# A change to a kernel

A Trainium2 kernel in raw Bass. Each change is traced through the code before it is run; then its result is given, and at the end why.

## The inputs

From the reference program:

~~~python
kernel_name = 'mk_adaln_d2_jaxref_r8_6cb7f1'
~~~

The reference program's inputs, by name, type and shape:

~~~text
L0_attn_x: float32 [8, 1024, 128]
L0_attn_time_decay: float32 [128]
L0_attn_time_first: float32 [128]
L0_attn_time_mix_k: float32 [128]
L0_attn_time_mix_v: float32 [128]
L0_attn_time_mix_r: float32 [128]
L0_attn_Wk: float32 [128, 128]
L0_attn_Wv: float32 [128, 128]
L0_attn_Wr: float32 [128, 128]
L0_attn_Wo: float32 [128, 128]
L0_ffn_centroids: float32 [8, 128]
L0_ffn_w1: float32 [8, 128, 512]
L0_ffn_b1: float32 [8, 512]
L0_ffn_w2: float32 [8, 512, 128]
L0_ffn_b2: float32 [8, 128]
L0_ffn_gamma: float32 [8, 128]
L0_ffn_beta: float32 [8, 128]
L0_c: float32 [8, 128]
L0_wmod: float32 [128, 768]
L1_attn_Wq: float32 [3, 128, 128]
L1_attn_bq: float32 [3, 128]
L1_attn_Wk: float32 [3, 128, 128]
L1_attn_bk: float32 [3, 128]
L1_attn_Wv: float32 [3, 128, 128]
L1_attn_bv: float32 [3, 128]
L1_attn_Wo: float32 [3, 128, 128]
L1_attn_bo: float32 [3, 128]
L1_attn_omega: float32 [3, 8, 4]
L1_attn_ln1_g: float32 [3, 128]
L1_attn_ln1_b: float32 [3, 128]
L1_attn_ln2_g: float32 [3, 128]
L1_attn_ln2_b: float32 [3, 128]
L1_attn_W1: float32 [3, 128, 512]
L1_attn_bf1: float32 [3, 512]
L1_attn_W2: float32 [3, 512, 128]
L1_attn_bf2: float32 [3, 128]
L1_ffn_tile_sigs: float32 [8, 32]
L1_ffn_W: float32 [8, 128, 128]
L1_ffn_b: float32 [8, 128]
L1_c: float32 [8, 128]
L1_wmod: float32 [128, 768]
~~~

## The kernel

This version passes the check below. Parts that the changes do not touch are left out, as marked.

~~~python
from contextlib import ExitStack
import numpy as np
import concourse.bass as bass
from concourse import mybir
F32 = mybir.dt.float32
BF16 = mybir.dt.bfloat16
I32 = mybir.dt.int32
U32 = mybir.dt.uint32
ALU = mybir.AluOpType
ACT = mybir.ActivationFunctionType
AX = mybir.AxisListType.X
P = 128
NB, SEQ, D = 8, 1024, 128
CPB = SEQ // P
NCHUNK = NB * CPB
GC = 4
G = GC * P
GROUPS = NCHUNK // GC
HALVES = CPB // GC
PAIRS = NB // 2
E, FF = 8, 512
# ... lines 22 to 24 left out
L, HEADS, DH, M = 3, 16, 8, 8
# ... lines 26 to 33 left out
TQ = 8
TABLE = TILES
BLOCKS_OF = [len(range(q, TILES, TQ)) for q in range(TQ)]
NULLS = TABLE - NCHUNK
REGION = (NCHUNK + 1) * P
RING = 16
QUARTERS = NCHUNK // RING
PT, DPOS = 8, 32
# ... lines 42 to 49 left out
for _name, _n in (("ident", P), ("ones", P), ("before", P), ("half", P), ("sign", P), ("own_head", GW), ("causal", SUB),
                  ("mask_a", HQ), ("mask_b", HQ), ("rank8", E), ("tile_start", TABLE), ("number", NCHUNK), ("spare_number", E + NULLS), ("region", E), ("channel", 1), ("minus_half", CPB), ("minus_one", CPB), ("eps", CPB)):
# ... lines 52 to 54 left out
def constants():
# ... lines 56 to 77 left out
    put("spare_number", (NCHUNK + np.arange(E + NULLS)[None, :]) * P + p)
# ... lines 79 to 91 left out
    def begin(self, step, before=0):
# ... lines 93 to 106 left out
    def sb(self, name, shape, dt=F32):
        return self.ctx.enter_context(self.nc.sbuf_tensor(name, shape, dt))
    def sem(self, name):
        return self.ctx.enter_context(self.nc.semaphore(name))
def modulation(k, block, row, batch):
    return k.mod[:, block, :, :].rearrange("p r b -> p (r b)")[:, bass.ds(batch + row * NB, 1)]
# ... lines 113 to 116 left out
def row_of(ap, n=GC):
    return ap.unsqueeze(1).to_broadcast([P, n, D])
def setup(nc, k, ins):
    with ExitStack() as ctx:
# ... lines 121 to 144 left out
        rows = [(0, GA, k.ga0), (0, GB, k.gb0), (1, CA, k.ca1), (1, SA, k.sa1), (1, GA, k.ga1), (1, GB, k.gb1)]
# ... lines 146 to 153 left out
        with nc.Block() as block:
# ... lines 155 to 169 left out
            def _(act):
# ... lines 171 to 176 left out
                for b in range(PAIRS):
                    for at in (b, NB - 1 - b):
                        act.dma_start(k.x[:, at * CPB:(at + 1) * CPB, :],
                                      ins["L0_attn_x"][at].rearrange("(c p) d -> p c d", p=P)).then_inc(x_loaded, 16)
# ... lines 181 to 239 left out
            def _(pe):
# ... lines 241 to 243 left out
                for i in range(2):
                    for r in range(6):
                        at = (i * 6 + r) * NB
                        last = nc.tensor.matmul(k.ps[3][:, at:at + NB], wmod[i][:, r * D:(r + 1) * D], silu[:, i, :], start=True, stop=True)
# ... lines 248 to 330 left out
def mixer(nc, k, ins):
    with ExitStack() as ctx:
# ... lines 333 to 370 left out
        class Group:
            def __init__(self, s, n):
                it, self.half = divmod(n, HALVES)
# ... lines 374 to 376 left out
                self.count, self.turn = n * 2 + s, it * 2 + s
        UNITS = PAIRS * HALVES
# ... lines 379 to 382 left out
        with nc.Block() as block:
# ... lines 384 to 387 left out
            def _(dve):
# ... lines 389 to 412 left out
                def totals(g):
                    s = g.s
                    dve.wait_ge(den_ready, g.count + 1)
                    for state in (aa[s], bb[s]):
                        if g.half == HALVES - 1:
# ... lines 418 to 581 left out
                                            cst(k, "ones").rearrange("p (b a d) -> p b a d", a=HQ, b=HQ), ALU.mult)
                for l in range(L):
                    nc.gpsimd.tensor_tensor(k.omega[:, l, :].rearrange("p (g m) -> p g m", m=M // 2),
                                            k.omega_rep[:, l, :].unsqueeze(1).to_broadcast([P, 2 * HEADS, M // 2]),
                                            cst(k, "sign").rearrange("p (g m) -> p g m", m=M // 2), ALU.mult)
            @block.tensor
            def _(pe):
                def transposed(g):
                    pe.wait_ge(xn_ready, g.count + 1)
                    if g.n > 1:
                        pe.wait_ge(x_done, g.count - 3)
                    for c in range(GC):
                        last = nc.tensor.transpose(bank(g.s, A)[:, c * P:(c + 1) * P], xn[g.s][:, c, :], cst(k, "ident"))
                    last.then_inc(xT_ready, 1)
                def project(g, i):
                    nc.tensor.matmul(bank(g.s, K + i)[:], k.mixed[:, 0, i, :], hT[g.s][:, 1:1 + G], start=True, stop=False)
                    return nc.tensor.matmul(bank(g.s, K + i)[:], k.mixed[:, 1, i, :], hT[g.s][:, 0:G], start=False, stop=True)
                def projections(pair):
                    for g in pair:
                        pe.wait_ge(hT_ready, g.count + 1)
                        if g.n:
                            pe.wait_ge(diff_ready, g.count - 1)
                        project(g, 0).then_inc(key_ready, 1)
                    for g in pair:
                        if g.n:
                            pe.wait_ge(scans_done, g.count - 1)
                        project(g, 1)
                        project(g, 2).then_inc(value_ready, 1)
                def output(g):
                    pe.wait_ge(wo_ready, g.turn + 1)
                    if g.n:
                        pe.wait_ge(x_done, g.count - 1)
                    pe.wait_ge(rw_ready, g.count + 1)
                    for c in range(GC):
                        last = nc.tensor.matmul(bank(g.s, A)[:, c * D:(c + 1) * D], rw[g.s][:, c * P:(c + 1) * P], wo[g.s][:], start=True, stop=True)
                    last.then_inc(out_ready, 1)
                picked = k.choice[:].rearrange("p c t -> p (c t)")
                nc.tensor.matmul(bank(1, R)[:, 0:CPB * PT], cst(k, "before"), picked, start=True, stop=True)
                nc.tensor.matmul(bank(1, R)[:, CPB * PT:2 * CPB * PT], cst(k, "ones"), picked, start=True, stop=True).then_inc(order_counts, 1)
                for g in first:
                    transposed(g)
                pe.wait_ge(order_taken, 1)
                projections(first)
                for _, now, then in units:
                    if then:
                        for g in then:
                            transposed(g)
                        projections(then)
                    for g in now:
                        output(g)
def experts(nc, k):
    with ExitStack() as ctx:
        m = Mem(nc, ctx)
        two = range(2)
        each = lambda name, shape, n=2, dt=F32: [m.sb(f"ex_{name}{i}", shape, dt) for i in range(n)]
        PLAIN = D + 2
        ROW = PLAIN + D
        ALPHA, NUMBER = D, D + 1
        SPARE = E + NULLS
        feats = m.sb("ex_feats", [P, NCHUNK, D])
        xn, fT = each("xn", [P, GC, D]), each("fT", [P, G])
        stats = m.sb("ex_stats", [P, CPB, 6])
# ... lines 644 to 650 stand in the diff
        posf = m.sb("ex_posf", [P, CPB])
        runs = m.sb("ex_runs", [P, E, CPB + 1])
        resets = m.sb("ex_resets", [P, E, CPB + 1])
        past_all = m.sb("ex_past", [P, TABLE * E])
        reached = past_all[:, 0:E * NCHUNK].rearrange("p (e n) -> p e n", n=NCHUNK)
        counted, ntile, padded, last_row = (m.sb(f"ex_{n}", [P, E]) for n in ("counted", "ntile", "padded", "last_row"))
        tile_e, tile_w, tile_row = (m.sb(f"ex_{n}", [P, TABLE]) for n in ("tile_e", "tile_w", "tile_row"))
        tile_at = m.sb("ex_tile_at", [P, 2, TABLE], I32)
        spare_at = m.sb("ex_spare_at", [P, E], I32)
        AT_E, AT_ROW = range(2)
        y_all = m.sb("ex_y", [P, TQ * D])
        xs = [rows[0][:, q, :] for q in range(TQ)]
        yb = [y_all[:, q * D:(q + 1) * D] for q in range(TQ)]
        place = each("place", [P, 1], TQ, U32)
        xsT = each("xsT", [P, P])
        past, before = (t[:, 0:TABLE * E].rearrange("p (t e) -> p t e", e=E) for t in (past_all, y_all))
        w1 = [t[:] for t in fT]
        hidT = [t[:] for t in xn]
        sorted_x = nc.dram_tensor("sorted_x", [E * REGION + NULLS * P, ROW], F32).ap()
        token_y = k.token_y = nc.dram_tensor("token_y", [(NCHUNK + SPARE) * P, D], F32).ap()
        s_ = lambda name: m.sem("ex_" + name)
        (spare_set, null_stored, stats_ready, rstd_ready, xn_ready, xT_ready, fT_ready, back_ready, feats_ready, amax_ready,
         ea_ready, onehot_ready, counts_ready, pos_ready, number_ready, fstats_ready, frstd_ready, rows_ready, tiles_ready, padded_stored) = (
            s_(n) for n in ("spare_set", "null_stored", "stats_ready", "rstd_ready", "xn_ready", "xT_ready", "fT_ready", "back_ready", "feats_ready",
                            "amax_ready", "ea_ready", "onehot_ready", "counts_ready", "pos_ready", "number_ready", "fstats_ready",
                            "frstd_ready", "rows_ready", "tiles_ready", "padded_stored"))
# ... lines 677 to 683 stand in the diff
        bank = lambda s, i: k.ps[4 * s + i]
        A, B, C, N = range(4)
        by_chunk = lambda ap: ap.rearrange("p (c e) -> p c e", e=E)
        x_at = lambda c: k.x[:, bass.ds(c, 1), :].squeeze(1)
        real = lambda b: 0 <= b < NB
        reused = lambda b: (scattered[b % 2], 16 * CPB * (b // 2))
        PIECE = 24
        class Experts:
            def __init__(self, eng, name):
                self.eng, self.known = eng, []
                self.regs = [[eng.alloc_register(f"ex_{name}{i}_{j}") for j in range(PIECE)] for i in two]
            def __getitem__(self, n):
                if n == len(self.known):
                    regs = self.regs[n // PIECE % 2][:min(PIECE, TILES - n)]
                    self.eng.load(regs, tile_at[0:1, AT_E, n:n + len(regs)])
                    self.known += [self.eng.snap(r, min_val=0, max_val=E - 1) for r in regs]
                return self.known[n]
        TURNS = range(-2, NB)
        with nc.Block() as block:
            @block.vector
            def _(dve):
                st = Steps(dve, vec_route, 0)
                each_expert = lambda t: t[:].unsqueeze(2).to_broadcast([P, CPB, E])
                def input_statistics(b):
                    statistics(nc, lambda c: x_at(b * CPB + c), stats, mv[b % 2], CPB).then_inc(stats_ready, 1)
                def input_shift(b):
                    dve.wait_ge(rstd_ready, b + 1)
                    nc.vector.scalar_tensor_tensor(shift[b % 2][:], mv[b % 2][:, :, 0], -1.0, rstd[b % 2][:], ALU.mult, ALU.mult).then_inc(shift_ready, 1)
                def feature_statistics(b):
                    dve.wait_ge(feats_ready, b * 2 + 2)
                    statistics(nc, lambda c: feats[:, b * CPB + c, :], fstats, fmv, CPB).then_inc(fstats_ready, 1)
                def feature_shift(b):
                    dve.wait_ge(frstd_ready, b + 1)
                    nc.vector.scalar_tensor_tensor(fshift[:], fmv[:, :, 0], -1.0, frstd[:], ALU.mult, ALU.mult).then_inc(fshift_ready, 1)
                def gates(b):
                    dve.wait_ge(ea_ready, b + 1)
                    if b >= 2:
                        dve.wait_ge(*reused(b))
                    st.done(nc.vector.tensor_scalar(alpha[:], alpha[:], 1.0, None, ALU.add))
                    nc.vector.reciprocal(rows[b % 2][:, :, ALPHA], alpha[:])
                    nc.vector.tensor_copy(rows[b % 2][:, :, NUMBER], cst(k, "number")[:, b * CPB:(b + 1) * CPB]).then_inc(number_ready, 1)
                def gate_rows(b):
                    if b >= 2:
                        dve.wait_ge(*reused(b))
                    nc.vector.tensor_copy(rows[b % 2][:, :, PLAIN:ROW], row_of(k.gb0[:, b, :], CPB)).then_inc(gates_placed, 1)
                def choices(b):
                    dve.wait_ge(back_ready, b * 2 + 2)
                    for s in two:
                        st.mark(nc.vector.tensor_copy(aff[:, s * GC:(s + 1) * GC, :], by_chunk(bank(s, C)[:, 0:GC * E])))
                    st.wait()
                    nc.vector.tensor_reduce(amax[:], aff[:], AX, ALU.max).then_inc(amax_ready, 1)
                    dve.wait_ge(amax_ready, b + 1)
                    st.done(nc.vector.tensor_tensor(ranked[:], aff[:], each_expert(amax), ALU.is_ge))
                    st.done(nc.vector.tensor_tensor(ranked[:], ranked[:], cst(k, "rank8").unsqueeze(1).to_broadcast([P, CPB, E]), ALU.mult))
                    st.done(nc.vector.tensor_reduce(vmax[:], ranked[:], AX, ALU.max))
                    nc.vector.tensor_tensor(onehot[:], ranked[:], each_expert(vmax), ALU.is_equal).then_inc(onehot_ready, 1)
                def places(b):
                    st.mark(nc.vector.tensor_copy(runs[:, :, 0], runs[:, :, CPB]))
                    dve.wait_ge(counts_ready, b + 1)
                    st.wait()
                    st.done(nc.vector.tensor_copy(runs[:, :, 1:1 + CPB], bank(1, N)[:, 0:CPB * E].rearrange("p (c e) -> p e c", e=E)))
                    whole = lambda t: t[:].rearrange("p e c -> p (e c)")
# ... lines 746 to 754 left out
                nc.vector.memset(spare[:, :, 0:NUMBER], 0.0)
                nc.vector.tensor_copy(spare[:, :, NUMBER], cst(k, "spare_number")).then_inc(spare_set, 1)
                nc.vector.memset(resets[:], 1.0).then_inc(spare_set, 1)
                dve.wait_ge(spare_set, 2)
                nc.vector.memset(resets[:, :, 0:1], 0.0)
                nc.vector.tensor_copy(runs[:, :, CPB], cst(k, "region")).then_inc(spare_set, 1)
                dve.wait_ge(spare_set, 3)
                for b in TURNS:
                    if real(b + 2):
                        input_shift(b + 2)
                    if real(b + 3):
                        input_statistics(b + 3)
                    if real(b):
                        feature_shift(b)
                        gates(b)
                        gate_rows(b)
                    if real(b + 1):
                        choices(b + 1)
                        feature_statistics(b + 1)
                        places(b + 1)
                st = Steps(dve, vec_tiles, 0)
                st.done(nc.vector.tensor_tensor(counted[:], runs[:, :, CPB], cst(k, "region"), ALU.subtract))
                st.done(nc.vector.tensor_tensor(reached, counted[:].unsqueeze(2).to_broadcast([P, E, NCHUNK]),
                                                cst(k, "tile_start")[:, 0:NCHUNK].unsqueeze(1).to_broadcast([P, E, NCHUNK]), ALU.is_gt))
                st.done(nc.vector.tensor_reduce(ntile[:], reached, AX, ALU.add))
                st.done(nc.vector.tensor_scalar(padded[:], ntile[:], float(P), None, ALU.mult))
                st.done(nc.vector.tensor_tensor_scan(last_row[:], cst(k, "ones")[:, 0:E], padded[:], 0.0, ALU.mult, ALU.add))
                nc.vector.tensor_copy(spare_at[:], runs[:, :, CPB]).then_inc(pos_ready, 1)
                st.done(nc.vector.tensor_tensor(past, cst(k, "tile_start").unsqueeze(2).to_broadcast([P, TABLE, E]),
                                                last_row[:].unsqueeze(1).to_broadcast([P, TABLE, E]), ALU.is_ge))
                st.mark(nc.vector.tensor_tensor(before, past, padded[:].unsqueeze(1).to_broadcast([P, TABLE, E]), ALU.mult))
                st.done(nc.vector.tensor_reduce(tile_e[:], past, AX, ALU.add))
                st.mark(nc.vector.tensor_reduce(tile_row[:], before, AX, ALU.add))
                st.mark(nc.vector.tensor_scalar(tile_w[:], tile_e[:], float(E - 1), None, ALU.min))
                st.done(nc.vector.tensor_scalar(tile_e[:], tile_e[:], float(REGION), None, ALU.mult))
                st.mark(nc.vector.tensor_copy(tile_at[:, AT_E, :], tile_w[:]))
                st.done(nc.vector.tensor_tensor(tile_e[:], tile_e[:], cst(k, "tile_start"), ALU.add))
                nc.vector.tensor_tensor(tile_at[:, AT_ROW, :], tile_e[:], tile_row[:], ALU.subtract).then_inc(tiles_ready, 1)
                dve.wait_ge(tiles_ready, 1)
                st.wait()
                def weights(e, i):
                    nc.vector.tensor_copy(w1[i], k.ew1[:].rearrange("p e f -> p (e f)")[:, bass.ds(e * FF, FF)]).then_inc(w1_ready, 1)
                def last_hidden(n, e, i):
                    dve.wait_ge(h_ready, n + 1)
                    nc.vector.tensor_scalar(hidT[i][:, FT - 1, :], k.ps[2 + i][:, 0:P], k.eb1[:, bass.ds(e * FT + (FT - 1), 1)], 0.0,
                                            ALU.add, ALU.max).then_inc(hid_vec, 1)
                def result(n, e, q):
                    if n >= TQ:
                        dve.wait_ge(y_stored[q], 16 * (n // TQ))
                    nc.vector.tensor_copy(place[q][:], xs[q][:, NUMBER:NUMBER + 1])
                    dve.wait_ge(y_sum, n + 1)
                    st.done(nc.vector.tensor_tensor(yb[q], k.ps[6 + q % 2][:, 0:D], k.eb2[:].rearrange("p e d -> p (e d)")[:, bass.ds(e * D, D)], ALU.add))
                    nc.vector.scalar_tensor_tensor(yb[q], yb[q], xs[q][:, ALPHA:ALPHA + 1], xs[q][:, PLAIN:ROW], ALU.mult, ALU.mult).then_inc(y_ready, 1)
                e = Experts(dve, "vector_expert")
                weights(e[0], 0)
                weights(e[1], 1)
                last_hidden(0, e[0], 0)
                weights(e[2], 0)
                for n in range(TILES):
                    if n + 1 < TILES:
                        last_hidden(n + 1, e[n + 1], (n + 1) % 2)
                    if n + 3 < TILES:
                        weights(e[n + 3], (n + 1) % 2)
# ... lines 818 to 823 stand in the diff
                nc.gpsimd.tensor_tensor(layer_rows[:, RBO, 1:L, :], layer_rows[:, RBO, 1:L, :], layer_rows[:, RB2, 0:L - 1, :], ALU.add)
                nc.gpsimd.tensor_tensor(layer_rows[:, RB1, :, :], layer_rows[:, RB1, :, :], layer_rows[:, RBF2, :, :], ALU.add)
                for b in range(NB):
                    pool.wait_ge(number_ready, b + 1)
                    pool.wait_ge(pos_ready, b + 1)
                    pool.wait_ge(gates_placed, b + 1)
                    pool.wait_ge(rows_ready, b + 1)
                    for c in range(CPB):
                        nc.gpsimd.indirect_dma_start(sorted_x, bass.IndirectOffsetOnAxis(ap=pos[b % 2][:, c:c + 1], axis=0),
                                                     rows[b % 2][:, c, :], None).then_inc(scattered[b % 2], 16)
                st = Steps(pool, pool_steps, 0)
                AHEAD = 2
                assert TQ == CPB and TILES >= NB * TQ - 1
                def store(n):
                    q = n % TQ
                    pool.wait_ge(y_ready, n + 1)
                    nc.gpsimd.indirect_dma_start(token_y, bass.IndirectOffsetOnAxis(ap=place[q][:, 0:1], axis=0),
                                                 yb[q], None).then_inc(y_stored[q], 16)
                half_at = lambda t, g: t[:, g * GC:(g + 1) * GC, :]
                def features_scaled(g):
                    f = half_at(feats, g)
                    st.mark(nc.gpsimd.tensor_tensor(f, f, row_of(k.gb0[:, g // HALVES, :]), ALU.mult))
                def features_added(g):
                    x = half_at(k.x, g)
                    st.wait()
                    nc.gpsimd.tensor_tensor(x, x, half_at(feats, g), ALU.add).then_inc(f_added, 1)
                for g in range((NB - AHEAD) * HALVES, NB * HALVES):
                    features_scaled(g)
# ... lines 852 to 861 stand in the diff
            @block.scalar
            def _(act):
                st = Steps(act, act_route, 0)
                def input_deviation(b):
                    act.wait_ge(stats_ready, b + 1)
                    inverse_deviation_by_log(nc, st, k, rstd[b % 2], mv[b % 2]).then_inc(rstd_ready, 1)
                def normalised(b):
                    act.wait_ge(shift_ready, b + 1)
                    for c in range(CPB):
                        s, j = divmod(c, GC)
                        last = nc.scalar.activation(xn[s][:, j, :], x_at(b * CPB + c), ACT.Identity, bias=shift[b % 2][:, c:c + 1], scale=rstd[b % 2][:, c:c + 1])
                        if j == GC - 1:
                            last.then_inc(xn_ready, 1)
                def modulated(b):
                    act.wait_ge(xT_ready, b * 2 + 2)
                    for s in two:
                        nc.scalar.activation(fT[s][:], bank(s, A)[:], ACT.Identity,
                                             bias=modulation(k, 0, SB, b), scale=modulation(k, 0, CB, b)).then_inc(fT_ready, 1)
                def feature_deviation(b):
                    act.wait_ge(fstats_ready, b + 1)
                    inverse_deviation_by_log(nc, st, k, frstd, fmv).then_inc(frstd_ready, 1)
                def feature_rows(b):
                    act.wait_ge(fshift_ready, b + 1)
                    if b >= 2:
                        act.wait_ge(*reused(b))
                    for c in range(CPB):
                        last = nc.scalar.activation(rows[b % 2][:, c, 0:D], feats[:, b * CPB + c, :], ACT.Identity,
                                                    bias=fshift[:, c:c + 1], scale=frstd[:, c:c + 1])
                    last.then_inc(rows_ready, 1)
                def features(b):
                    for s in two:
                        act.wait_ge(back_ready, b * 2 + s + 1)
                        nc.scalar.activation(feats[:, b * CPB + s * GC:b * CPB + (s + 1) * GC, :],
                                             bank(s, B)[:].rearrange("p (c d) -> p c d", d=D), ACT.Copy).then_inc(feats_ready, 1)
                def gate_exponential(b):
                    act.wait_ge(amax_ready, b + 1)
                    if b:
                        act.wait_ge(number_ready, b)
                    nc.scalar.activation(alpha[:], amax[:], ACT.Exp, scale=-1.0).then_inc(ea_ready, 1)
                for b in TURNS:
                    if real(b + 2):
                        input_deviation(b + 2)
                    if real(b + 1):
                        modulated(b + 1)
                    if real(b):
                        feature_deviation(b)
                        feature_rows(b)
                    if real(b + 1):
                        features(b + 1)
                        gate_exponential(b + 1)
                    if real(b + 2):
                        normalised(b + 2)
                act.wait_ge(tiles_ready, 1)
                def scaled_rows(n, at, i):
                    act.wait_ge(tT_ready, n + 1)
                    nc.scalar.activation(xsT[i][:], k.ps[4 + i][:, 0:P], ACT.Identity, bias=k.ebeta[:, bass.ds(at, 1)],
                                         scale=k.egamma[:, bass.ds(at, 1)]).then_inc(tT_taken, 1)
                e = Experts(act, "scalar_expert")
                scaled_rows(0, e[0], 0)
                scaled_rows(1, e[1], 1)
                for n in range(TILES):
                    act.wait_ge(h_ready, n + 1)
                    for t in range(FT - 1):
                        last = nc.scalar.activation(hidT[n % 2][:, t, :], k.ps[n % 2][:, t * P:(t + 1) * P], ACT.Relu,
                                                    bias=k.eb1[:, bass.ds(e[n] * FT + t, 1)])
                    last.then_inc(hid_act, 1)
                    if n + 2 < TILES:
                        scaled_rows(n + 2, e[n + 2], n % 2)
            @block.tensor
            def _(pe):
                ident = cst(k, "ident")
                def transposed(b):
                    for s in two:
                        pe.wait_ge(xn_ready, b * 2 + s + 1)
                        for c in range(GC):
                            last = nc.tensor.transpose(bank(s, A)[:, c * P:(c + 1) * P], xn[s][:, c, :], ident)
                        last.then_inc(xT_ready, 1)
                def affinities(b):
                    for s in two:
                        pe.wait_ge(fT_ready, b * 2 + s + 1)
                        for c in range(GC):
                            nc.tensor.matmul(bank(s, C)[:, c * E:(c + 1) * E], fT[s][:, c * P:(c + 1) * P], k.centroids[:], start=True, stop=True)
                        for c in range(GC):
                            last = nc.tensor.transpose(bank(s, B)[:, c * D:(c + 1) * D], fT[s][:, c * P:(c + 1) * P], ident)
                        last.then_inc(back_ready, 1)
                def counts(b):
                    pe.wait_ge(onehot_ready, b + 1)
                    flat = onehot[:].rearrange("p c e -> p (c e)")
                    nc.tensor.matmul(bank(0, N)[:, 0:CPB * E], cst(k, "before"), flat, start=True, stop=True)
                    nc.tensor.matmul(bank(1, N)[:, 0:CPB * E], cst(k, "ones"), flat, start=True, stop=True).then_inc(counts_ready, 1)
                for b in TURNS:
                    if real(b + 1):
                        affinities(b + 1)
                        counts(b + 1)
                    if real(b + 2):
                        transposed(b + 2)
                pe.wait_ge(tiles_ready, 1)
                def turned(n):
                    q = n % TQ
                    pe.wait_ge(xs_loaded[q], 16 * (n // TQ + 1))
                    nc.tensor.transpose(k.ps[4 + q % 2][:, 0:P], xs[q][:, 0:D], ident).then_inc(tT_ready, 1)
                def hidden(n):
                    q = n % 2
                    pe.wait_ge(tT_taken, n + 1)
                    pe.wait_ge(w1_ready, n + 1)
                    for t in range(FT):
                        o = k.ps[q % 2][:, t * P:(t + 1) * P] if t < FT - 1 else k.ps[2 + q % 2][:, 0:P]
                        last = nc.tensor.matmul(o, w1[q % 2][:, t * P:(t + 1) * P], xsT[q % 2][:], start=True, stop=True)
                    last.then_inc(h_ready, 1)
                def summed(n, e, q):
                    pe.wait_ge(hid_act, n + 1)
                    pe.wait_ge(hid_vec, n + 1)
                    for t in range(FT):
                        last = nc.tensor.matmul(k.ps[6 + q % 2][:, 0:D], hidT[q % 2][:, t, :],
                                                k.ew2[:].rearrange("p e t d -> p (e t d)")[:, bass.ds(e * FF + t * D, D)],
                                                start=(t == 0), stop=(t == FT - 1))
                    last.then_inc(y_sum, 1)
                e = Experts(pe, "tensor_expert")
                e[0]
                turned(0)
                turned(1)
                hidden(0)
                for n in range(TILES):
                    if n + 2 < TILES:
                        turned(n + 2)
                    if n + 1 < TILES:
                        hidden(n + 1)
                    summed(n, e[n], n % TQ)
# ... lines 990 to 1007 stand in the diff
                    at = sp.value_load(tile_at[0:1, AT_ROW, bass.ds(n, 1)], min_val=0, max_val=E * REGION + (NULLS - 1) * P)
                    sp.dma_start(xs[q], sorted_x[bass.ds(at, P), :]).then_inc(xs_loaded[q], 16)
                for n in range(TILES):
                    if n >= TQ:
                        sp.wait_ge(y_ready, n - TQ + 1)
                    load(n, n % TQ)
def attention(nc, k, ins, out):
    with ExitStack() as ctx:
        m = Mem(nc, ctx)
        two = range(2)
        each = lambda name, shape: [m.sb(f"at_{name}{s}", shape) for s in two]
        stats = each("stats", [P, GC, 6])
        mv = each("mv", [P, GC, 2])
        rstd = each("rstd", [P, GC])
        xmv = each("xmv", [P, GC, 2])
        xrstd = each("xrstd", [P, GC])
        den = each("den", [P, NSUB, HQ])
        carry = [[m.sb(f"at_carry{l}{s}", [P, GW]) for s in two] for l in range(L)]
        resets = m.sb("at_resets", [P, GW, SLOT])
        keep = m.sb("at_keep", [P, HALVES])
        wu = m.sb("at_wu", [P, L, D]), k.omega
        feature_bias = m.sb("at_feature_bias", [P, 2, L])
        gain_out, bias_out = k.ga1, m.sb("at_bias_out", [P, NB, D])
        t_stats, t_mv, t_rstd, t_shift = ([m.sb(f"ti_{n}{i}", [P, TROWS] + w) for i in two]
                                          for n, w in (("stats", [6]), ("mv", [2]), ("rstd", []), ("shift", [])))
        WIDE, SUBS = [("xn", [GC, D]), ("xres", [GC, D]), ("xT", [G]), ("sqq", [G]), ("sqk", [G]), ("vT", [G]), ("kf", [G]), ("qf", [G]),
                      ("kt", [GC, P]), ("v1", [GC, HQ, HQ, DV]), ("state", [GW * SLOT + 12]), ("qa", [NSUB, HQ, SUB])], [
                          ("kb", [NSUB, HQ, SUB]), ("weights", [2, 2, 8, 2, SUB]), ("vb", [NSUB, HQ, HQ, DV])]
        bytes_of = lambda shapes: 4 * sum(int(np.prod(w)) for _, w in shapes)
        with ExitStack() as streams:
            of = Mem(nc, streams)
            second = {n: of.sb(f"at_{n}1", [P] + w) for n, w in WIDE + SUBS}
            first = {n: of.sb(f"at_{n}0", [P] + w) for n, w in WIDE + SUBS}
        xn, xres, xT, sqq, sqk, vT, kf, qf, kt, v1, state, qa, kb, weights, vb = ([first[n], second[n]] for n, _ in WIDE + SUBS)
        state = [t[:, 0:GW * SLOT].rearrange("p (w j) -> p w j", j=SLOT) for t in state]
        FOUR, HELD = NB // 2, 6
        back = [m.sb(f"ti_back{i}", [P, CPB, FOUR, D]) for i in two]
        m.sb("ti_behind_back", [P, (bytes_of(WIDE + SUBS) - 2 * 4 * CPB * FOUR * D) // 4])
        held = [m.sb(f"ti_rows{n}", [P, TROWS, D]) for n in range(HELD)]
        m.sb("ti_behind_rows", [P, (bytes_of(WIDE) - HELD * 4 * TROWS * D) // 4])
        t_weights, t_bias = m.sb("ti_weights", [P, TBLOCKS, D]), m.sb("ti_bias", [P, TROWS, D])
        rows = held + held[:NB - HELD]
        t_hT = [t[:].rearrange("p b d -> p (b d)")[:, i * G:(i + 1) * G] for t in (k.ca1, k.sa1) for i in two]
        tile_y = [nc.dram_tensor(f"tile_y{i}", [TROWS * P, FOUR * D], F32).ap() for i in two]
        tokens = lambda t: [t[s][:].rearrange("p (c d) -> p c d", d=D) for s in two]
        att = [kf[s][:].rearrange("p (g b d) -> p g b d", g=NSUB, d=DH) for s in two]
        res = kt
        outcome, hn = tokens(qf), tokens(sqk)
        attT, hT = sqq, vT
        hidden = [qa[s][:].rearrange("p j a i -> p (j a i)").rearrange("p (t n) -> p t n", t=FT) for s in two]
        hres = xn
        wT = kb[0][:].rearrange("p j b i -> p (j b i)")
        s_ = lambda name: m.sem("at_" + name)
        (mod_stats, mod_rstd, mod_ready, xn_ready, xT_ready, xT_taken, xres_ready, kvq_ready, kq_taken,
         vtok_ready, v1_ready, vb_ready, feat_ready, queries_ready, kb_ready, kt_ready, sum_ready, sum_taken, state_ready,
         score_ready, weight_ready, out_ready, att_ready, wo_ready, hn_ready, hT_ready,
         hres_ready, hid_ready, hid_taken, ff_ready, last_ready, outcome_free, vk_taken, hT_taken, res_stats, res_rstd) = (s_(n) for n in (
             "mod_stats", "mod_rstd", "mod_ready", "xn_ready", "xT_ready", "xT_taken", "xres_ready", "kvq_ready", "kq_taken",
              "vtok_ready", "v1_ready", "vb_ready", "feat_ready", "queries_ready", "kb_ready", "kt_ready",
             "sum_ready", "sum_taken", "state_ready", "score_ready", "weight_ready", "out_ready", "att_ready",
             "wo_ready", "hn_ready", "hT_ready", "hres_ready", "hid_ready", "hid_taken", "ff_ready",
             "last_ready", "outcome_free",
# ... lines 1070 to 1080 left out
        cols_scaled, wu_ready, wu_taken = (s_(n) for n in ("cols_scaled", "wu_ready", "wu_taken"))
# ... lines 1082 to 1087 left out
        class Here:
            def __init__(self, s, l, half, turn):
                group = turn * HALVES + half
                ready, turns = (mod_ready, group * 2 + s) if l == 0 else (xn_ready, (group * (L - 1) + l - 1) * 2 + s)
                self.input = [(ready, turns * GC + c + 1) for c in range(GC)]
                self.before = not isinstance(turn, int) or turn + half + l > 0
                self.s, self.l, self.count, self.turn, self.group = s, l, (group * L + l) * 2 + s, group * 2 + s, group
                self.batch, self.chunk, self.half = group // HALVES + s * PAIRS, group * GC + s * (NCHUNK // 2), half
        LAYERS = 2 * L
        BODY = LAYERS * HALVES
# ... lines 1098 to 1101 left out
        unit = lambda i: divmod(i, UNITS)
# ... lines 1103 to 1106 left out
        layer_at = lambda i, turn: Here(i % 2, i // 2 % L, i // LAYERS % HALVES, turn + i // BODY)
        def slots(eng, st=None):
            trio = lambda i, turn: (layer_at(i, turn), layer_at(i - 1, turn), layer_at(i + 1, turn))
# ... lines 1110 to 1121 left out
        row = lambda i, l: row_of(k.rows[:, i, l, :])
# ... lines 1123 to 1125 left out
        with nc.Block() as block:
            @block.sync
            def _(sp):
# ... lines 1129 to 1131 left out
                for half in two:
                    sp.load(regs, k.block_at[0:1, half * len(regs):(half + 1) * len(regs)])
                    for i, r in enumerate(regs):
                        at = sp.snap(r, min_val=0, max_val=(PT - 1) * D)
                        j = half * len(regs) + i
                        g, q = divmod(j, P // TB)
                        sp.dma_start(t_bias[q * TB:(q + 1) * TB, g, :], flat_bias[bass.ds(at, D)].partition_broadcast(TB)).then_inc(bias_loaded, 16)
# ... lines 1139 to 1141 left out
                sp.wait_ge(outcome_free, 2 * HALVES * PAIRS - 1)
# ... lines 1143 to 1170 left out
            def _(dve):
# ... lines 1172 to 1188 left out
                def weights_copied(half):
                    dve.load(regs, k.block_at[0:1, half * len(regs):(half + 1) * len(regs)])
                    for j, r in enumerate(regs):
                        at = dve.snap(r, min_val=0, max_val=(PT - 1) * D)
                        last = nc.vector.tensor_copy(t_weights[:, half * len(regs) + j, :], k.tilesT[:].rearrange("d t o -> d (t o)")[:, bass.ds(at, D)])
                    last.then_inc(weights_ready, 1)
                def tile_result(i):
# ... lines 1196 to 1200 left out
                    if n == NB - 1:
                        dve.wait_ge(y_biased, i + 1)
                        nc.vector.tensor_tensor(part, part, row_of(k.gb1[:, order[n], :], size(PARTS[u])), ALU.mult).then_inc(y_last, 1)
# ... lines 1204 to 1228 left out
                x_at = lambda h: lambda c: k.x[:, bass.ds(h.chunk + c, 1), :].squeeze(1)
# ... lines 1230 to 1232 left out
                def mod_normalise(h):
                    dve.wait_ge(mod_rstd, h.turn + 1)
# ... lines 1235 to 1332 left out
            def _(act):
                st = Steps(act, act_steps, 0)
                def mod_deviation(h):
                    act.wait_ge(mod_stats, h.turn + 1)
# ... lines 1337 to 1378 left out
                def slot(a, f, then):
# ... lines 1380 to 1402 left out
                    if a:
                        act.wait_ge(feat_ready, n * 2 + 2)
                        if l == 0 and a.before:
                            act.wait_ge(outcome_free, a.turn - 1)
# ... lines 1407 to 1435 left out
                for i in two:
                    at = 2 * G + i * L * D
                    last = nc.scalar.activation(flat(wu[i][:]), k.psum[:, at:at + L * D], ACT.Copy, scale=SCALE)
# ... lines 1439 to 1444 left out
            def _(pool):
                st = Steps(pool, pool_steps, POOL_STEPS)
                def slot(a, f, then=None):
                    if a:
                        s, n, l = a.s, a.count, a.l
                        gain, bias = ((row_of(k.ca1[:, bass.ds(a.batch, 1), :].squeeze(1)), row_of(k.sa1[:, bass.ds(a.batch, 1), :].squeeze(1))) if l == 0 else
# ... lines 1451 to 1454 left out
                    if f:
# ... lines 1456 to 1459 left out
                        if l == L - 1:
                            pool.wait_ge(last_ready, f.turn + 1)
                            y, x4 = outcome[s], k.x[:, bass.ds(f.chunk, GC), :]
                            st.done(nc.gpsimd.tensor_tensor(y, y, row_of(gain_out[:, bass.ds(f.batch, 1), :].squeeze(1)), ALU.mult))
                            st.done(nc.gpsimd.tensor_tensor(y, y, row_of(bias_out[:, bass.ds(f.batch, 1), :].squeeze(1)), ALU.add))
                            nc.gpsimd.tensor_tensor(x4, x4, y, ALU.add).then_inc(outcome_free, 1)
                            pool.wait_ge(outcome_free, f.turn + 1)
                            for c in range(GC):
                                at = k.tile_pos[:, f.half * GC + c:f.half * GC + c + 1]
                                nc.gpsimd.indirect_dma_start(k.tile_rows[f.batch], bass.IndirectOffsetOnAxis(ap=at, axis=0),
                                                             k.x[:, f.chunk + c, :], None).then_inc(scattered[order.index(f.batch)], 16)
                def tile_scaled(i):
# ... lines 1472 to 1474 left out
                    nc.gpsimd.tensor_tensor(part, part, row_of(k.gb1[:, order[n], :], size(PARTS[u])), ALU.mult).then_inc(y_scaled, 1)
                def gather(i, c):
# ... lines 1477 to 1480 left out
                    nc.gpsimd.indirect_dma_start(back[i][:, c, :, :].rearrange("p f d -> p (f d)"), None,
                                                 tile_y[i], bass.IndirectOffsetOnAxis(ap=k.tile_pos[:, c:c + 1], axis=0)).then_inc(gathered[c // 2], 16)
# ... lines 1483 to 1496 left out
                for turn, (a, f, then) in enumerate(slots(pool, st)):
                    slot(a, f, then)
                    if turn % LAYERS == 2 and turn // LAYERS + 1 < NB:
                        expert_part(turn // LAYERS + 1)
                    if turn == 1:
# ... lines 1502 to 1505 left out
            def _(pe):
                ident = cst(k, "ident")
                mm = nc.tensor.matmul
                def feature_weights():
# ... lines 1510 to 1514 left out
                    for i in two:
                        for l in range(L):
                            at = 2 * G + (i * L + l) * D
                            last = mm(k.psum[:, at:at + D], wT[:, (i * L + l) * D:(i * L + l + 1) * D], k.omega[:, l, :], start=True, stop=True)
# ... lines 1519 to 1674 left out
VEC_STEPS = HALVES * 2 * L * (6 + 1 + 1)
POOL_STEPS = HALVES * 2 * (L * (1 + 1) + 2)
def build(nc, ins, out, parts=("mixer", "experts", "attention")):
    with ExitStack() as ctx:
# ... lines 1679 to 1702 left out
        k.rows_by_queue = [m.sem(f"rows_by_queue{q}") for q in range(TQ)]
        k.rows_by_pool = [m.sem(f"rows_by_pool{q}") for q in range(TQ)]
        with ExitStack() as first:
            m0 = Mem(nc, first)
            k.gb0 = m0.sb("gb0_rows", [P, NB, D])
# ... lines 1708 to 1747 left out
~~~

## The check

Each version is built for the chip and then run in the instruction-level simulator with its race detector on. The run must end, and the outputs must be finite and agree with the reference within bounds. A version can fail by a data race, a semaphore race, a deadlock, NaN or inf, wrong values, a read of memory that it has not written, or a refusal by the build. The simulator fills memory that was never written with NaN and refuses most reads of bytes that still belong to an earlier tile.

## Change 1, to the kernel above

~~~diff
--- before.py
+++ after.py
@@ -644,7 +644,7 @@
         mv, rstd, shift = (each(n, [P, CPB] + w) for n, w in (("mv", [2]), ("rstd", []), ("shift", [])))
         fstats, fmv, frstd, fshift = (m.sb(f"ex_{n}", [P, CPB] + w) for n, w in (("fstats", [6]), ("fmv", [2]), ("frstd", []), ("fshift", [])))
         rows = each("rows", [P, CPB, ROW])
-        spare = m.sb("ex_spare", [P, SPARE, PLAIN])
+        spare = m.sb("ex_spare", [P, SPARE, ROW])
         pos = each("pos", [P, CPB], dt=U32)
         aff, ranked, onehot = (m.sb(f"ex_{n}", [P, CPB, E]) for n in ("aff", "ranked", "onehot"))
         amax, alpha, vmax = (m.sb(f"ex_{n}", [P, CPB]) for n in ("amax", "alpha", "vmax"))
@@ -677,7 +677,7 @@
         (w1_ready, tT_ready, tT_taken, h_ready, hid_act, hid_vec, y_sum, y_ready) = (
             s_(n) for n in ("w1_ready", "tT_ready", "tT_taken", "h_ready", "hid_scalar", "hid_vector", "y_sum", "y_ready"))
         (f_added, shift_ready, fshift_ready) = (s_(n) for n in ("f_added", "shift_ready", "fshift_ready"))
-        gates_placed = s_("gates_placed")
+        gates_placed, spare_gates = s_("gates_placed"), s_("spare_gates")
         scattered = [s_(f"scattered{i}") for i in two]
         xs_loaded, y_stored = k.rows_by_queue, k.rows_by_pool
         vec_route, vec_tiles, act_route, pool_steps = s_("vector_route"), s_("vector_tiles"), s_("scalar_route"), s_("pool_steps")
@@ -818,6 +818,7 @@
                     result(n, e[n], n % TQ)
             @block.gpsimd
             def _(pool):
+                nc.gpsimd.memset(spare[:, :, PLAIN:ROW], 0.0).then_inc(spare_gates, 1)
                 layer_rows = k.rows[:]
                 RBO, RB1, RBF2, RB2 = 0, 2, 3, 5
                 nc.gpsimd.tensor_tensor(k.sa1[:], k.sa1[:], layer_rows[:, RBO, 0, :].unsqueeze(1).to_broadcast([P, NB, D]), ALU.add)
@@ -852,10 +853,9 @@
                     features_added(g)
                 for n in range(TILES):
                     store(n)
-                    if n < (NB - AHEAD) * TQ and n % 4 == 0:
-                        features_scaled(n // 4)
-                    if n < (NB - AHEAD) * TQ and n % 4 == 2:
-                        features_added(n // 4)
+                    turn, rest = divmod(n, 3)
+                    if rest == 0 and turn < 2 * (NB - AHEAD) * HALVES:
+                        (features_added if turn % 2 else features_scaled)(turn // 2)
                 pool.wait_ge(f_added, NB * HALVES)
                 for q in range(TQ):
                     pool.wait_ge(y_stored[q], 16 * BLOCKS_OF[q])
@@ -990,18 +990,16 @@
             @block.sync
             def _(sp):
                 sp.wait_ge(spare_set, 1)
-                any_gate = k.gb0[:, 0, :]
                 nulls = sorted_x[E * REGION:E * REGION + NULLS * P, :].rearrange("(j p) d -> p j d", p=P)
-                sp.dma_start(nulls[:, :, 0:PLAIN], spare[:, E:SPARE, :]).then_inc(null_stored, 16)
-                sp.dma_start(nulls[:, :, PLAIN:ROW], row_of(any_gate, NULLS)).then_inc(null_stored, 16)
-                sp.wait_ge(null_stored, 32)
+                sp.wait_ge(spare_gates, 1)
+                sp.dma_start(nulls, spare[:, E:SPARE, :]).then_inc(null_stored, 16)
+                sp.wait_ge(null_stored, 16)
                 sp.wait_ge(pos_ready, NB + 1)
                 for e in range(E):
                     at = sp.value_load(spare_at[0:1, e:e + 1], min_val=0, max_val=E * REGION - P)
-                    sp.dma_start(sorted_x[bass.ds(at, P), 0:PLAIN], spare[:, e, :]).then_inc(padded_stored, 16)
-                    sp.dma_start(sorted_x[bass.ds(at, P), PLAIN:ROW], any_gate).then_inc(padded_stored, 16)
+                    sp.dma_start(sorted_x[bass.ds(at, P), :], spare[:, e, :]).then_inc(padded_stored, 16)
                 sp.wait_ge(tiles_ready, 1)
-                sp.wait_ge(padded_stored, 32 * E)
+                sp.wait_ge(padded_stored, 16 * E)
                 for i in two:
                     sp.wait_ge(scattered[i], NB // 2 * (16 * CPB))
                 def load(n, q):
~~~

### Trace

1. The hunks in order.
- `spare` goes from `[P, SPARE, PLAIN]` to `[P, SPARE, ROW]`.
- A semaphore `spare_gates` is added.
- The first Pool instruction is now a memset of `spare[:, :, PLAIN:ROW]`, incrementing `spare_gates` by 1.
- The Pool tile loop spaces `features_scaled` and `features_added` by three tiles, alternating over `turn`, instead of by `n % 4`.
- The SP queue writes null and padding rows of `sorted_x` with one DMA each instead of two, drops the read of `k.gb0`, waits on `spare_gates`, and halves two thresholds (32 to 16, `32 * E` to `16 * E`).

2. Width of `spare`. `PLAIN = D + 2` is 130 and `ROW` is 258. Is every byte written before it is read? Columns 0..128 come from `memset(spare[:, :, 0:NUMBER], 0.0)`, with `NUMBER` = 129. Column 129 comes from the `tensor_copy` of `spare_number`. Columns 130..257 come from the Pool memset. All three cover the whole middle dim of `SPARE` entries, so no hole remains.

3. Two engines write into one tensor. Do the VectorE writes and the Pool memset overlap? Per entry they cover 0..129 and 130..257, which are disjoint bytes, so neither order matters. The Pool memset is a fp32 SBUF write with one strided free dim, legal for GpSimd, and touches no PSUM. The Trainium skill, on SBUF, describes the shared VectorE/GpSimd port pair as a lock, which costs time only.

4. SP reading `spare`. The order is `sp.wait_ge(spare_set, 1)`, then `sp.wait_ge(spare_gates, 1)`, then the DMA. Does `spare_set >= 1` cover both VectorE writes? The first increment is attached to the NUMBER copy, issued after the memset on VectorE, whose queue the skill calls strict FIFO. The second increment, on the `resets` memset, comes later on that queue. `spare_gates` has exactly one increment, attached to the memset itself, and one waiter. The Pool page's step 4 puts write completion at data landed in SBUF for all eight cores. Both parts are therefore present when the DMA reads. Nothing rewrites `spare` afterwards, so the late padding DMAs meet no WAR.

5. Shapes of the merged DMAs. `nulls` is `p j d` with `[128, NULLS, 258]`, and `spare[:, E:SPARE, :]` is `[128, NULLS, 258]`. `sorted_x[bass.ds(at, P), :]` is `[128, 258]`, and `spare[:, e, :]` is the same. Partition is dim 0 on the SBUF side and the rows are contiguous. All are legal.

6. DMA counts. `null_stored` gets one DMA, 16, and the wait is 16. `padded_stored` gets `E` = 8 DMAs, 128, and the wait is `16 * E` = 128. The skill's DMA page warns that intermediate counts of shared semaphores prove nothing; here the total is awaited, so every share must have landed. No wait was lost: `pos_ready >= NB + 1`, `tiles_ready` and the `scattered` waits still precede `load`.

7. Can padding rows collide with scattered tokens, now that whole rows are written together? The old pair of DMAs wrote the same 258 columns at the same `at`. `spare_at` is `runs[:, :, CPB]`, the region base plus the count, so rows begin just past the last token of expert e. The tokens occupy earlier rows. `REGION = (NCHUNK + 1) * P` leaves 128 rows beyond even 8192 tokens. The regions are disjoint from each other and from the nulls.

8. Values. A spare row formerly carried gates from `gb0`; now it carries 0. In `result`, `yb * ALPHA * gates` with ALPHA = 0 is 0 in both forms, with finite inputs. Its NUMBER points at token rows from `NCHUNK * P` upward, outside the real tokens. The values of real tokens do not change. The gates of real tokens still come from `gate_rows`.

9. The Pool loop. `(NB - AHEAD) * HALVES` is 6 * 2 = 12 groups, so `turn` runs to 23. n = 0: scaled(0). n = 3: added(0). n = 6: scaled(1). n = 33: turn 11, added(5). n = 66: turn 22, scaled(11). n = 69: turn 23, added(11). `st.mark` and `st.wait` still alternate, so each add waits for its own scale. The old form ended at n = 46.

10. Does the loop reach n = 69? `pool.wait_ge(f_added, NB * HALVES)` needs 16: groups 12..15 give 4 in the code before the loop, and the loop must give 12. If `TILES` were 69 or less, added(11) would be skipped and Pool would hang. `TILES` is defined in an omitted line, and the printed assert only gives at least 63. The design bounds it: 8192 tokens over 8 experts in blocks of 128 can need at most 64 + 7 = 71 tiles, and a kernel safe for any routing needs 71. `min(PIECE, TILES - n)` with 24 also fits 71. With 71, n = 69 is the penultimate trip. The hang is unlikely but not excluded by a printed line.

11. Does spreading features later create a conflict? `feats` was last read by `feature_statistics` and `feature_rows`, and Pool waited for `rows_ready` of all eight batches before this phase. `k.x` was last read by `normalised`, whose results lead through the same chain. `w1`, `hidT`, `xs` and `yb` alias `fT`, `xn`, `rows` and `y_all`, not `feats`. `k.gb0` is only read. Pool then waits for `f_added` 16 before the block ends.

12. Deadlock check. The Pool memset waits on nothing and comes first, so SP's new wait is always met. `store(n)` waits for `y_ready`; features wait only on Pool's own steps. VectorE's `y_stored` wait and SP's `y_ready` wait see later stores at worst, with no cycle.

13. Space. With `NULLS` = 7, `SPARE` is 15 and growth is 15 * 128 * 4 = 7680 bytes per partition. The persistent tensors in `build` are omitted, so the total cannot be formed. The experts' own buffers come to roughly 85 KB. A refusal is possible but no printed line shows it. One more semaphore is small beside the attention phase's list.

14. Weighing. No certain fault appears. The riskiest new access is SP's DMA of the gate columns of `spare`, closed by `sp.wait_ge(spare_gates, 1)`. The remaining risks are the unseen `TILES` (a hang if under 70) and the unseen SBUF total. The forecast is a pass.

Verdict before the run: it passes the check (chance of passing: 83 in 100).

### Result

The version passed the check. It also gave the right result on a Trainium2 chip.

## Why change 1 passed

A near version produced NaN or inf:

~~~text
NonfiniteError: sorted_x has 15872 nan elements, 48.06201550387597%
~~~

From that version to this one:

~~~diff
--- before.py
+++ after.py
@@ -645,5 +645,5 @@
         fstats, fmv, frstd, fshift = (m.sb(f"ex_{n}", [P, CPB] + w) for n, w in (("fstats", [6]), ("fmv", [2]), ("frstd", []), ("fshift", [])))
         rows = each("rows", [P, CPB, ROW])
-        spare = m.sb("ex_spare", [P, SPARE, PLAIN])
+        spare = m.sb("ex_spare", [P, SPARE, ROW])
         pos = each("pos", [P, CPB], dt=U32)
         aff, ranked, onehot = (m.sb(f"ex_{n}", [P, CPB, E]) for n in ("aff", "ranked", "onehot"))
@@ -678,5 +678,5 @@
             s_(n) for n in ("w1_ready", "tT_ready", "tT_taken", "h_ready", "hid_scalar", "hid_vector", "y_sum", "y_ready"))
         (f_added, shift_ready, fshift_ready) = (s_(n) for n in ("f_added", "shift_ready", "fshift_ready"))
-        gates_placed = s_("gates_placed")
+        gates_placed, spare_gates = s_("gates_placed"), s_("spare_gates")
         scattered = [s_(f"scattered{i}") for i in two]
         xs_loaded, y_stored = k.rows_by_queue, k.rows_by_pool
@@ -819,4 +819,5 @@
             @block.gpsimd
             def _(pool):
+                nc.gpsimd.memset(spare[:, :, PLAIN:ROW], 0.0).then_inc(spare_gates, 1)
                 layer_rows = k.rows[:]
                 RBO, RB1, RBF2, RB2 = 0, 2, 3, 5
@@ -991,10 +992,11 @@
                 sp.wait_ge(spare_set, 1)
                 nulls = sorted_x[E * REGION:E * REGION + NULLS * P, :].rearrange("(j p) d -> p j d", p=P)
-                sp.dma_start(nulls[:, :, 0:PLAIN], spare[:, E:SPARE, :]).then_inc(null_stored, 16)
+                sp.wait_ge(spare_gates, 1)
+                sp.dma_start(nulls, spare[:, E:SPARE, :]).then_inc(null_stored, 16)
                 sp.wait_ge(null_stored, 16)
                 sp.wait_ge(pos_ready, NB + 1)
                 for e in range(E):
                     at = sp.value_load(spare_at[0:1, e:e + 1], min_val=0, max_val=E * REGION - P)
-                    sp.dma_start(sorted_x[bass.ds(at, P), 0:PLAIN], spare[:, e, :]).then_inc(padded_stored, 16)
+                    sp.dma_start(sorted_x[bass.ds(at, P), :], spare[:, e, :]).then_inc(padded_stored, 16)
                 sp.wait_ge(tiles_ready, 1)
                 sp.wait_ge(padded_stored, 16 * E)
~~~

Whole blocks of `sorted_x` are loaded: `sp.dma_start(xs[q], sorted_x[bass.ds(at, P), :])` reads all 258 columns, padding and null rows included. Scatters fill only the token rows, so the rest must come from `spare`. Removing the two `any_gate` DMAs leaves columns 130 to 257 of those rows with one writer. The lines that supply it are `nc.gpsimd.memset(spare[:, :, PLAIN:ROW], 0.0).then_inc(spare_gates, 1)`, `sp.wait_ge(spare_gates, 1)` and the full-width DMAs. SP waits on `null_stored` and `padded_stored` before it loads.

The near version has `spare` only `PLAIN` wide and stores `0:PLAIN`, with no writer for the gates of those rows. Its message fits: 15872 / 0.4806 = 33024 = 128 × 258, one block, and 15872 = 124 × 128, the 128 gate columns of 124 rows. Likely it is a block load with 4 token rows and 124 padding rows; the message does not name the instruction.

The deciding rule comes from the check: never-written memory holds NaN. An ALPHA of 0 does not excuse a NaN gate, since the load already reads it. The near version on a chip: not run.

The trace in hindsight. The forecast was right. Steps 2, 4 and 5 decide it: every column of `spare` has a writer, both writers are waited for, and whole rows are stored. Step 6 closes the thresholds: one null DMA gives 16, eight padding DMAs give 128.

Recounted: 12 groups end at n = 69, at most 64 + 7 = 71 blocks, and 15 × 128 × 4 = 7680 bytes of growth. 

Steps 10 and 13 rested on left-out lines. The result settles both: the build found space, and the Pool loop reached its sixteenth `f_added`, so `TILES` is at least 70. Step 2 asked about holes in `spare` itself, which is the near version's fault carried one buffer further, into `sorted_x`.

To carry over. When separate DMAs that fill some columns of a DRAM row are removed, check that the remaining store covers every column a later whole-row load reads, that its source buffer is written across that width, and that each writer is waited for.
